# A change to a kernel

A Trainium2 kernel in raw Bass. Each change is traced through the code before it is run; then its result is given, and at the end why.

## The inputs

From the reference program:

~~~python
kernel_name = 'mk_decoder_preln_d1_seqx_r4_b1fb13'
~~~

The reference program's inputs, by name, type and shape:

~~~text
x: float32 [16, 128, 512]
ctx_2048: float32 [16, 128, 512]
mask_BxS2_ik0: int32 [16, 128]
L0_attn_Wqkv: float32 [512, 1536]
L0_attn_bqkv: float32 [1536]
L0_attn_Wo: float32 [512, 512]
L0_attn_bo: float32 [512]
L0_xattn_Wq: float32 [512, 512]
L0_xattn_bq: float32 [512]
L0_xattn_Wk: float32 [512, 512]
L0_xattn_bk: float32 [512]
L0_xattn_Wv: float32 [512, 512]
L0_xattn_bv: float32 [512]
L0_xattn_Wo: float32 [512, 512]
L0_xattn_bo: float32 [512]
L0_xattn_ln_gamma: float32 [512]
L0_xattn_ln_beta: float32 [512]
L0_xattn_residual_scale: float32 []
L0_ffn_gate_weight: float32 [64, 512]
L0_ffn_Wg: float32 [64, 352, 512]
L0_ffn_Wu: float32 [64, 352, 512]
L0_ffn_Wd: float32 [64, 512, 352]
L0_ffn_Sg: float32 [704, 512]
L0_ffn_Su: float32 [704, 512]
L0_ffn_Sd: float32 [512, 704]
~~~

## The kernel

This version passes the check below. Parts that the changes do not touch are left out, as marked.

~~~python
import concourse.bass as bass
from concourse import mybir
import math
from contextlib import ExitStack
F32 = mybir.dt.float32
F32R = mybir.dt.float32r
BF16 = mybir.dt.bfloat16
F16 = mybir.dt.float16
I32 = mybir.dt.int32
U32 = mybir.dt.uint32
ALU = mybir.AluOpType
ACT = mybir.ActivationFunctionType
AX = mybir.AxisListType.X
P = 128
BATCH, SEQ, H = 16, 128, 512
T = BATCH * SEQ
KC = H // P
# ... lines 18 to 22 left out
E, TOPK, GROUPS, TOPG = 64, 6, 8, 3
GSIZE = E // GROUPS
CAP = 192
SLOTS = E * CAP
# ... lines 27 to 32 left out
def matmul3(pe, out, a, b, first, last):
    (ah, al), (bh, bl) = a, b
    pe.matmul(out, al, bh, start=first, stop=False)
    pe.matmul(out, ah, bl, start=False, stop=False)
    return pe.matmul(out, ah, bh, start=False, stop=last)
def transpose4(pe, bank, src, ident):
    for c in range(KC):
        ins = pe.transpose(bank[:, c * P:(c + 1) * P], src[:, c * P:(c + 1) * P], ident)
# ... lines 41 to 56 left out
        self.eng, self.sem, self.n = eng, sem, 0
# ... lines 58 to 68 left out
def self_uses():
    proj = [("qk", 0, i) for i in range(2 * KC)] + [("v", 0)]
    ex = [[("x", t) for t in range(b, 2 * XQ, 2)] for b in range(2)]
    for t in range(BATCH):
        one, two = self_extra(t)
        proj += [one] if one else []
# ... lines 75 to 87 left out
def self_phase(nc, x_in, pieces, bqkv, bo, out_x, stage, ident, kept, ctx_in, bk, bq, ahead_pieces, early):
    with ExitStack() as ctx:
# ... lines 90 to 94 left out
        def sem(name):
            sems.append(nc.alloc_semaphore("s_" + name))
            return sems[-1]
        def ring(make, name, n, *a):
            return [make(f"{name}{b}", *a) for b in range(n)]
        proj_use, ex_use = self_uses()
        W = XQ * P
        wi = kept["wqk"]
        wv = kept["wv"]
# ... lines 104 to 112 left out
        x_sb = kept["v"][0:3]
        xn = kept["v"][3:5]
# ... lines 115 to 117 left out
        xT = kept["xT"]
        qkT = kept["qkT"]
        cx_sb = kept["x"]
# ... lines 121 to 151 left out
        s_pj = sem("projection_in_psum")
# ... lines 153 to 190 left out
        def bank_of(use):
            return proj_use[use] % 2
        def filled(use):
            return proj_use[use] + 1
        def emptied(use):
            return proj_use[use] // 2 + 1
# ... lines 197 to 288 left out
        def _(pool):
# ... lines 290 to 299 left out
            chain.link(pool.tensor_scalar(bias_qk[:, 0:KC], bias_qk[:, 0:KC], SCALE, None, ALU.mult))
# ... lines 301 to 310 left out
            def attn_lo(t):
                pool.wait_ge(s_ah, t + 1)
                if t:
                    pool.wait_ge(s_pj, filled(("o", t - 1)))
# ... lines 315 to 337 left out
            for t in range(BATCH):
# ... lines 339 to 353 left out
                if t == 13:
                    pool.wait_ge(s_bk, 32)
                    pool.tensor_scalar(kept["bias_q"][:], kept["bias_q"][:], SCALE, None, ALU.mult).then_inc(s_bqs, 1)
# ... lines 357 to 360 left out
        def _(act):
# ... lines 362 to 365 left out
            act.dma_start(kept["bias_k"][:], bk.rearrange("(c p) -> p c", p=P),
                          allow_slow_non_contiguous=True).then_inc(s_bk, 16)
            act.dma_start(kept["bias_q"][:], bq.rearrange("(c p) -> p c", p=P),
                          allow_slow_non_contiguous=True).then_inc(s_bk, 16)
            def ctx_hi(m):
                act.wait_ge(s_kv[KC + m % 2], 16 * (m // 2 + 1))
                act.wait_ge(s_pj, filled(("v", 3 * XQ - 1) if m < XQ else ("cv", XQ - 1)))
# ... lines 373 to 376 left out
            def cross_x_hi(m):
                act.wait_ge(s_cxt, m + 1)
                act.wait_ge(s_pj, filled(("v", BATCH - 1)))
                act.activation(xT[1][0][:, :, m * P:(m + 1) * P], ex[(m + 1) % 2][:].rearrange("p (k s) -> p k s", k=KC),
                               ACT.Copy).then_inc(s_cxh, 1)
            def kv_hi(n):
                hi, _ = cross_weight(n)
                act.wait_ge(s_kv[n % KC], 16 * (n // KC + 1))
                act.wait_ge(s_pj, filled(("qk", QUADS - 1, 2 * KC - 1) if n < 2 * KC else ("v", BATCH - 1)))
                act.activation(hi, stage[:, n % KC, :], ACT.Copy).then_inc(s_kh, 1)
            def unit_out(use):
# ... lines 388 to 391 left out
                act.wait_ge(s_pj, filled(use))
                if kind == "ck":
                    act.wait_ge(s_sc, 3 * XQ)
                    act.activation(qkT[0][:, i, :], pj[bank_of(use)][:], ACT.Identity,
                                   bias=kept["bias_k"][:, i:i + 1]).then_inc(s_pr[bank_of(use)], 1)
                elif kind == "cq":
                    act.wait_ge(s_sc, BATCH)
                    act.activation(qkT[1][:, i, :], pj[bank_of(use)][:], ACT.Identity, bias=kept["bias_q"][:, i:i + 1],
                                   scale=SCALE).then_inc(s_pr[bank_of(use)], 1)
                else:
                    act.wait_ge(s_xt, BATCH)
                    act.activation(kept["v"][i][:], pj[bank_of(use)][:], ACT.Copy).then_inc(s_pr[bank_of(use)], 1)
# ... lines 404 to 411 left out
            def qk_out(q, i):
                use = ("qk", q, i)
                act.wait_ge(s_pj, filled(use))
                if q >= 2:
                    act.wait_ge(s_sc, XQ * (q - 1))
                act.activation(qkT[q % 2][:, i, :], pj[bank_of(use)][:], ACT.Identity, bias=bias_qk[:, i:i + 1],
# ... lines 418 to 433 left out
            def attn_hi(t):
                act.wait_ge(s_er[0], exchanged(0, ("pv", t)))
                if t:
                    act.wait_ge(s_pj, filled(("o", t - 1)))
# ... lines 438 to 452 left out
            for t in range(BATCH):
                one, two = self_extra(t)
# ... lines 455 to 458 left out
                if one:
                    unit_out(one)
# ... lines 461 to 505 left out
        def _(dve):
# ... lines 507 to 517 left out
            def normed(t):
# ... lines 519 to 521 left out
                dve.tensor_scalar(xn[t % 2][:], x_sb[t % 3][:], mv[t % 2][:, 0:1], rstd[t % 2][:, 0:1], ALU.subtract,
                                  ALU.mult).then_inc(s_xn, 1)
# ... lines 524 to 537 left out
            def v_out(t):
                use = ("v", t)
                dve.wait_ge(s_pj, filled(use))
# ... lines 541 to 570 left out
            def attn_out(t):
# ... lines 572 to 575 left out
                dve.tensor_tensor(attn[:], ex[0][:], rb[:], ALU.mult).then_inc(s_er[0], 1)
            def output(t):
                use = ("o", t)
                dve.wait_ge(s_pj, filled(use))
# ... lines 580 to 637 left out
        def _(pe):
# ... lines 639 to 652 left out
            def project_qk(q, i):
# ... lines 654 to 659 left out
                ins.then_inc(s_pj, 1)
            def project_v(t):
# ... lines 662 to 667 left out
                ins.then_inc(s_pj, 1)
            def unit(use):
# ... lines 670 to 692 left out
                ins.then_inc(s_pj, 1)
            def project_out(t):
# ... lines 695 to 699 left out
                ins.then_inc(s_pj, 1)
            def scores(t):
# ... lines 702 to 707 left out
                for c in range(KC):
                    for j in range(HPC):
                        r = slice(j * HD, (j + 1) * HD)
                        ins = pe.matmul(sc[j][:, c * P:(c + 1) * P], qkT[q % 2][r, c, toks], qkT[q % 2][r, KC + c, toks],
# ... lines 712 to 748 left out
            for t in range(BATCH):
                q, r = divmod(t, XQ)
                more = q + 1 < QUADS
                if more and r == 0:
                    for b in range(2):
                        last = XQ * (q + 2) - 2 + b
                        pe.wait_ge(s_er[ex_of(last)], exchanged(ex_of(last), ("x", last)))
                one, two = self_extra(t)
                scores(t)
                if one:
                    unit(one)
# ... lines 760 to 785 left out
CROSS_GROUPS = ((0, 1), (1, 3), (3, 5), (5, 7), (7, 9), (9, 11), (11, 13), (13, 15), (15, 16))
PAIR = 2
# ... lines 788 to 801 left out
def cross_context(t):
    q, r = divmod(t, XQ)
    if q + 2 >= QUADS:
        return []
# ... lines 806 to 812 stand in the diff
    for t in range(BATCH + 2):
        units = cross_units(t)
        proj += units[0:2]
        ex[1] += [("rb", t - 1)] if 1 <= t <= BATCH else []
# ... lines 817 to 826 left out
def cross_phase(nc, x_in, ctx_in, pieces, vecs, out_x, stage, kept, early, route, ident):
    with ExitStack() as ctx:
# ... lines 829 to 833 left out
        def sem(name):
            sems.append(nc.alloc_semaphore("c_" + name))
            return sems[-1]
        def ring(make, name, n, *a):
            return [make(f"{name}{b}", *a) for b in range(n)]
        proj_use, ex_use = cross_uses()
        W = XQ * P
        NG = len(CROSS_GROUPS)
        VR, XR = 6, 4
        wk = [w[:, :, 0:H] for w in kept["wqk"]]
        wv = [w[:, :, H:2 * H] for w in kept["wqk"]]
        wq = kept["wv"]
        wo = [sb("wo_hi", [P, KC, H], F32R), sb("wo_lo", [P, KC, H], F32R)]
        gate = [sb("gate_hi", [P, KC, E], F32R), sb("gate_lo", [P, KC, E], F32R)]
        bias_q = kept["bias_q"]
        bias_k = kept["bias_k"]
# ... lines 850 to 867 left out
        iota_cap = sb("iota_cap", [P, CAP], F16)
# ... lines 869 to 871 left out
        token = sb("token", [P, BATCH])
        tbase = sb("tbase", [E, BATCH])
        x_sb = kept["x"]
        stats = ring(sb, "stats", XR, [P, 6])
        mv = ring(sb, "mv", XR, [P, 2])
        rstd = ring(sb, "rstd", XR, [P, 1])
        nmr = ring(sb, "nmr", XR, [P, 1])
        ctx_sb = [kept["qkT"][1][:, KC + b, :] for b in range(2)]
# ... lines 880 to 885 stand in the diff
        rb = sb("rb", [P, H])
        attn = sb("attn", [P, H])
        aT = [sb("aT_hi", [P, KC, P], F32R), sb("aT_lo", [P, KC, P], F32R)]
        xb = [kept["qkT"][1][:, KC + 2 + b, :] for b in range(2)]
# ... lines 890 to 898 left out
        N1 = PAIR * TOPK * E
        counted = stage[:, 0:3, :].rearrange("p a b -> p (a b)")[:, 0:N1]
        onehot = [stage[:, 0:3, :].rearrange("p a b -> p (a b)")[:, N1 + b * N1 // 2:N1 + (b + 1) * N1 // 2].bitcast(F16)
                  for b in range(2)]
        entry = sb("entry", [P, PAIR * TOPK, CAP], F16)
# ... lines 904 to 907 left out
        prob = ring(sb, "prob", 2, [P, PAIR, E])
        gmax = sb("gmax", [P, PAIR, GROUPS])
        gtop = sb("gtop", [P, PAIR, 8])
        gidx = sb("gidx", [P, PAIR, 8], U32)
        gidf = sb("gidf", [P, PAIR, 8])
        gone = sb("gone", [P, PAIR, TOPG, GROUPS])
        gmask = sb("gmask", [P, PAIR, GROUPS])
        top = sb("top", [P, PAIR, 8])
        tidx = sb("tidx", [P, PAIR, 8], U32)
        tidf = sb("tidf", [P, PAIR, 8])
        chosen = sb("chosen", [P, PAIR + 1, E], BF16)
        posn = sb("posn", [P, PAIR, E])
        count = sb("count", [P, E])
        posk = sb("posk", [P, PAIR * TOPK])
        posm = sb("posm", [P, PAIR * TOPK])
        slotf = sb("slotf", [P, PAIR * TOPK])
        lmax = sb("lmax", [E, PAIR])
        lpos = sb("lpos", [E, PAIR])
# ... lines 926 to 942 left out
        s_pj = sem("projection_in_psum")
# ... lines 944 to 950 left out
        s_var3, s_rstd3, s_xf = sem("x3_var_ready"), sem("x3_rstd_ready"), sem("xf_ready")
        s_st, s_stf = ring(sem, "x3_stored", 2), ring(sem, "xf_stored", 2)
        s_ft, s_fh, s_fl = sem("xfT_in_psum"), sem("xfT_hi_ready"), sem("xfT_lo_ready")
        s_lg, s_lm = sem("logits_in_psum"), sem("logit_max_ready")
# ... lines 955 to 960 stand in the diff
            t, k, _, m = pieces[n][1]
            hi, lo = (wo, gate)[t]
            return (hi[:, k, :], lo[:, k, :]), m
        def bank_of(use):
            return proj_use[use] % 2
        def filled(use):
            return proj_use[use] + 1
        def emptied(use):
            return proj_use[use] // 2 + 1
        def exchanged(b, use):
            return ex_use[b][use] + 1
        def group_of(t):
            return [g for g, (a, b) in enumerate(CROSS_GROUPS) if a <= t < b][0]
        def context_count(m):
            return m - 2 * XQ + 1
        before = STAGES
# ... lines 977 to 1032 left out
        def _(pool):
# ... lines 1034 to 1037 left out
            def inv_std(m):
# ... lines 1039 to 1041 left out
                pool.tensor_scalar(nmr[m % XR][:], mv[m % XR][:, 0:1], rstd[m % XR][:, 0:1], -1.0, ALU.mult,
                                   ALU.mult).then_inc(s_rstd, 1)
            def context_lo(m):
                cols = slice(m % XQ * P, (m % XQ + 1) * P)
                pool.wait_ge(s_ch, context_count(m))
                pool.wait_ge(s_pj, filled(("v", m - XQ)))
# ... lines 1048 to 1055 left out
                pool.tensor_tensor(fac[:], fac[:], minus_half[:], ALU.pow).then_inc(s_fac, 1)
            def final_rstd(t):
                pool.wait_ge(s_var3, t + 1)
                if t:
                    pool.wait_ge(s_xf, t)
# ... lines 1061 to 1076 stand in the diff
                                      compare_op=ALU.not_equal, fill=1.0 + PROB_EPS, base=0, channel_multiplier=0))
                lk(pool.memset(pick[:, 0, KC:HD], 1.0))
                lk(pool.memset(spread[:], 0.0))
                lk(pool.affine_select(out=spread[:], in_=spread[:], pattern=[[-1, KC], [-HD, HPC], [0, HD]],
                                      compare_op=ALU.not_equal, fill=1.0, base=0, channel_multiplier=1))
# ... lines 1082 to 1091 left out
                lk(pool.affine_select(out=diag_pos[:], in_=diag_pos[:], pattern=[[1, P]],
                                      compare_op=ALU.is_equal, fill=0.0, base=0, channel_multiplier=-1))
                lk(pool.memset(chosen[:, PAIR, :], 0.0))
# ... lines 1095 to 1097 left out
                lk(pool.iota(iota_cap[:], pattern=[[1, CAP]], base=0, channel_multiplier=0,
                             allow_small_or_imprecise_dtypes=True))
                lk(pool.iota(token[:], pattern=[[P, BATCH]], base=0, channel_multiplier=1,
# ... lines 1101 to 1105 left out
                lk(pool.tensor_tensor(rs[:], rs[:], rs[:], ALU.mult))
# ... lines 1107 to 1109 left out
            for t in range(BATCH):
                if t >= 2:
                    final_rstd(t - 2)
                if t >= 1:
                    residual(t - 1)
                for m in cross_context(t):
# ... lines 1116 to 1132 stand in the diff
                (hi, _), m = split_piece(n)
                if n < KC:
                    act.wait_ge(early["wo"], 16 * KC)
                else:
                    act.wait_ge(s_stage[n % STAGES], 16)
                act.activation(hi, stage[:, n % STAGES, 0:m], ACT.Copy).then_inc(s_hi, 1)
            def context_hi(m):
                cols = slice(m % XQ * P, (m % XQ + 1) * P)
                act.wait_ge(s_c[m % 2], 16 * ((m - 2 * XQ) // 2 + 1))
                act.wait_ge(s_pj, filled(("v", m - XQ)))
                act.activation(cT[0][:, :, cols], ctx_sb[m % 2].rearrange("p (k s) -> p k s", k=KC),
                               ACT.Copy).then_inc(s_ch, 1)
            def x_hi(m):
                cols = slice(m % XQ * P, (m % XQ + 1) * P)
                act.wait_ge(s_xt, m - XQ + 1)
                if m >= 2 * XQ:
                    act.wait_ge(s_pj, filled(("q", m // XQ - 1, KC - 1)))
# ... lines 1150 to 1160 left out
            def values_out(use):
                t = use[1]
                act.wait_ge(s_pj, filled(use))
# ... lines 1164 to 1166 left out
            def unit_out(use):
# ... lines 1168 to 1171 left out
                act.wait_ge(s_pj, filled(use))
# ... lines 1173 to 1188 left out
            def attn_hi(t):
                if t < 0:
                    act.wait_ge(s_bvb, 1)
                else:
                    act.wait_ge(s_er[0], exchanged(0, ("pv", t)))
                    act.wait_ge(s_pj, filled(("o", t - 1)))
# ... lines 1195 to 1200 left out
            def route_exp(t):
# ... lines 1202 to 1205 left out
                act.activation(prob[g % 2][:, t - CROSS_GROUPS[g][0], :], ex[0][:, 0:E], ACT.Exp, bias=lneg[:, t:t + 1],
# ... lines 1207 to 1213 left out
            for t in range(BATCH):
                units = cross_units(t)
                fresh = cross_fresh(t)
                late = [u for u in (cross_units(t - 1)[2:3] if t else []) if u[0] == "q" and u[2] == 0]
# ... lines 1218 to 1223 left out
                for u in late:
# ... lines 1225 to 1258 left out
        def _(dve):
# ... lines 1260 to 1271 left out
            def small_constants():
                dve.wait_ge(s_mask, 16)
                link(dve.tensor_scalar(attend[:], imask[:], 0.5, None, ALU.is_gt))
                dve.tensor_scalar(not_bias[:], attend[:], 1.0, CLIP, ALU.subtract, ALU.mult).then_inc(s_att, 1)
            def delta_eps():
                dve.wait_ge(s_const, 1)
                link(dve.reciprocal(eps_rs[:], rs[:]))
                link(dve.tensor_scalar(eps_rs[:], eps_rs[:], LN_EPS, None, ALU.mult))
# ... lines 1280 to 1304 left out
            def attn_out(t):
# ... lines 1306 to 1308 left out
                dve.tensor_tensor(attn[:], ex[0][:], rb[:], ALU.mult).then_inc(s_er[0], 1)
            def values_bias():
                use = ("o", -1)
                dve.wait_ge(s_const, 1)
                dve.wait_ge(s_pj, filled(use))
                dve.tensor_tensor(bias_out[:], pj[bank_of(use)][:], bias_out[:], ALU.add).then_inc(s_pr[bank_of(use)], 1)
                dve.wait_ge(s_pr[bank_of(use)], emptied(use))
            def output(t):
                use = ("o", t)
                dve.wait_ge(s_pj, filled(use))
# ... lines 1319 to 1323 left out
            def delta(t):
                dve.wait_ge(s_fac, t + 1)
                link(dve.scalar_tensor_tensor(dlt, dlt, mv2[:, 0:1], gamma[:], ALU.subtract, ALU.mult))
# ... lines 1327 to 1329 left out
                dve.scalar_tensor_tensor(x3[t % 2][:], dlt, fac[:, 0:1], xb[t % 2], ALU.mult, ALU.add).then_inc(s_x3, 1)
# ... lines 1331 to 1341 left out
            def rank_experts(g):
                a, b = CROSS_GROUPS[g]
# ... lines 1344 to 1348 left out
                link(dve.tensor_tensor(pr, pr, lsum[:, a:b].unsqueeze(2).broadcast_to([P, n, E]), ALU.mult))
# ... lines 1350 to 1359 left out
                for i in range(n):
                    ins = dve.tensor_tensor(gone[:, i, :, :], iota8[:].unsqueeze(1).broadcast_to([P, TOPG, GROUPS]),
                                            gidf[:, i, 0:TOPG].unsqueeze(2).broadcast_to([P, TOPG, GROUPS]), ALU.is_equal)
# ... lines 1363 to 1366 left out
                link(dve.tensor_tensor(grouped, grouped, gmask[:, 0:n, :].rearrange("p t g -> p (t g)").unsqueeze(2)
                                       .broadcast_to([P, n * GROUPS, GSIZE]), ALU.mult))
            def choose_experts(g):
                a, b = CROSS_GROUPS[g]
                n = b - a
                pr = prob[g % 2]
                hot = onehot[g % 2]
# ... lines 1374 to 1383 left out
                dve.tensor_copy(route["weight"][:, a * TOPK:b * TOPK].rearrange("p (t k) -> p t k", k=TOPK),
                                top[:, 0:n, 0:TOPK])
                if g >= 2:
                    dve.wait_ge(s_tab, g - 1)
                for i in range(n):
                    ins = dve.tensor_tensor(hot[:, i * TOPK * E:(i + 1) * TOPK * E].rearrange("p (k e) -> p k e", k=TOPK),
                                            iota64[:].unsqueeze(1).broadcast_to([P, TOPK, E]),
                                            tidf[:, i, 0:TOPK].unsqueeze(2).broadcast_to([P, TOPK, E]), ALU.is_equal)
                link(ins)
                with nc.allow_low_precision(reason="zeros and a single one are summed"):
                    for i in range(n):
                        ins = dve.tensor_reduce(chosen[:, PAIR - n + i, :], onehot[g % 2][:, i * TOPK * E:(i + 1) * TOPK * E
                                                                                          ].rearrange("p (k e) -> p e k", k=TOPK),
                                                AX, ALU.add)
                    ins.then_inc(s_choice, 1)
            def place_tokens(g):
                a, b = CROSS_GROUPS[g]
                n = b - a
                cols = slice(a * TOPK, b * TOPK)
                m = slice(0, n * TOPK)
# ... lines 1404 to 1407 left out
                dve.tensor_tensor(count[:], sc[0][:, 0, n * E:(n + 1) * E], count[:], ALU.add).then_inc(s_posr, 1)
                for i in range(n):
                    part = slice(i * TOPK * E, (i + 1) * TOPK * E)
                    ins = dve.tensor_tensor(counted[:, part].rearrange("p (k e) -> p k e", k=TOPK),
# ... lines 1412 to 1423 stand in the diff
                                         float(CAP), posm[:, m].rearrange("p (t k) -> p t k", k=TOPK), ALU.mult, ALU.add)
                link(dve.tensor_reduce(lnew[:], lpos[:, 0:n], AX, ALU.max))
                dve.tensor_copy(route["slot"][:, cols], slotf[:, m])
                dve.tensor_tensor(last_tok[:], last_tok[:], lnew[:], ALU.max)
            def enter_names(g):
                dve.wait_ge(s_tab, g + 1)
                dve.tensor_tensor(route["table"][:, 0:CAP], sc[1][0:E, 0, 0:CAP], route["table"][:, 0:CAP],
                                  ALU.add).then_inc(s_tabr, 1)
# ... lines 1432 to 1436 left out
            for t in range(BATCH):
                fresh = cross_fresh(t)
                choosing, placing, entering = ([g for g in range(NG) if group_steps(g)[s] == t] for s in range(3))
# ... lines 1440 to 1470 left out
                for g in entering:
                    enter_names(g)
# ... lines 1473 to 1477 left out
                    choose_experts(g)
                row_sums(t)
            one, two, three = range(NG - 3, NG)
            delta(BATCH - 2)
            attn_out(BATCH - 1)
            attn_lo(BATCH - 1)
            place_tokens(one)
            output(BATCH - 1)
            final_lo(BATCH - 2)
            delta(BATCH - 1)
            route_max(BATCH - 2)
            rank_experts(two)
# ... lines 1490 to 1503 stand in the diff
        def _(pe):
            def fill(use):
                if emptied(use) > 1:
                    pe.wait_ge(s_pr[bank_of(use)], emptied(use) - 1)
# ... lines 1508 to 1512 left out
            def unit(use):
# ... lines 1514 to 1532 left out
                ins.then_inc(s_pj, 1)
# ... lines 1534 to 1536 left out
            def scores(t):
# ... lines 1538 to 1545 left out
                placed, entered = ([g for g in range(NG) if group_steps(g)[s] < t] for s in (1, 2))
                if placed:
                    pe.wait_ge(s_posr, len(placed))
                if entered:
                    pe.wait_ge(s_tabr, len(entered))
# ... lines 1551 to 1580 left out
            def project_out(t):
# ... lines 1582 to 1586 left out
                ins.then_inc(s_pj, 1)
# ... lines 1588 to 1597 left out
            def positions(t, g):
                a, b = CROSS_GROUPS[g]
                n = b - a
                pe.wait_ge(s_choice, g + 1)
                if t < BATCH:
                    pe.wait_ge(s_clip, 2 * t + 1)
                elif g:
                    pe.wait_ge(s_posr, g)
                out = sc[0][:, 1, :]
                for i in range(n):
                    pe.matmul(out[0:E, i * P:(i + 1) * P], chosen[:, PAIR - n + i, :], diag_pos[:], start=True, stop=True)
                out = sc[0][:, 0, :]
                pe.matmul(out[:, 0:(n + 1) * E], before_me[:], chosen[:, PAIR - n:PAIR + 1, :].rearrange("p t e -> p (t e)"),
                          start=True, stop=False)
                for i in range(n):
                    ins = pe.matmul(out[:, (i + 1) * E:(n + 1) * E].rearrange("p (t e) -> p t e", e=E), all_ones[:],
                                    chosen[:, PAIR - n + i, :].unsqueeze(1).broadcast_to([P, n - i, E]), start=False,
                                    stop=i == n - 1)
                ins.then_inc(s_pos, 1)
# ... lines 1617 to 1631 stand in the diff
                fresh = cross_fresh(t)
                scores(t)
                if t >= 1:
                    widen(t - 1)
                for u in units[0:1]:
                    unit(u)
                for g in range(NG):
                    if group_steps(g)[1] == t:
                        positions(t, g)
# ... lines 1641 to 1644 left out
                for g in range(NG):
                    if group_steps(g)[2] == t:
                        table_part(t, g)
# ... lines 1648 to 1662 left out
                if t == 2:
                    pe.wait_ge(s_const, 1)
                sums(t)
                attend_v(t)
            one, two, three = range(NG - 3, NG)
            widen(BATCH - 1)
            positions(BATCH, one)
            turn_final(BATCH - 2)
            project_out(BATCH - 1)
# ... lines 1672 to 1679 stand in the diff
M, MCH = 352, ((0, 128), (128, 128), (256, 96))
REST = CAP - P
XP = ((1, 0, 0, 128), (2, 1, 0, 64), (3, 1, 64, 64), (3, 0, 0, 128))
XPN = len(XP)
COLS = LANES * CAP // P
# ... lines 1685 to 1688 left out
class Pair:
# ... lines 1690 to 1693 left out
    def last(self):
# ... lines 1695 to 1699 left out
def expert_phase(nc, wg_in, wu_in, wd_in, xf, table, y_out, ident, shared_in, shared_raw, shared_loaded):
    turns = E // 2
    with ExitStack() as ctx:
# ... lines 1703 to 1707 left out
        def sem(name):
            sems.append(nc.alloc_semaphore("e_" + name))
            return sems[-1]
        def two(make, name, *a):
            return [make(f"{name}{b}", *a) for b in range(2)]
        names = sb("names", [P, E * CAP // P], U32)
# ... lines 1714 to 1723 left out
        h_raw = [two(sb, f"h_raw{p}_", [P, 3, CAP]) for p in range(2)]
# ... lines 1725 to 1727 left out
        low = two(sb, "low", [P, 2, CAP])
        total = sb("total", [P, 3, 2, CAP])
# ... lines 1730 to 1758 left out
        def before(g, b, n):
            if isinstance(g.n, int) and 2 * g.n + b < n:
                return None
            if n == 1:
                return (g, 0) if b == 1 else (g.last(), 1)
            return (g.last(), b)
        @block.sync
        def _(sp):
            def load_gu(g, b, first):
                if not first:
# ... lines 1769 to 1772 left out
            def load_d(g, b, first):
                if not first:
                    sp.wait_ge(s_dr, g.n - 1)
                row = (2 * g.n + b) * M
                raw, loaded = raw_d[g.odd][b], s_ld[g.odd][b]
                sp.dma_start(raw[:, 0:2, :], wd_in[bass.ds(row, 2 * P), :].rearrange("(c p) n -> p c n", p=P)
                             ).then_inc(loaded, 16)
                sp.dma_start(raw[0:96, 2, :], wd_in[bass.ds(row + 2 * P, 96), :]).then_inc(loaded, 16)
            def store_main(g, b):
                e = 2 * g.n + b
                sp.wait_ge(s_ym, e + 1)
                sp.dma_start(y_out[bass.ds(e * CAP, P), :], y_main[b][:]).then_inc(s_stm[b], 16)
            def store_rest(g):
                sp.wait_ge(s_yr, g.n + 1)
                for b in range(2):
                    sp.dma_start(y_out[bass.ds((2 * g.n + b) * CAP + P, REST), :], y_rest[b * REST:(b + 1) * REST, :]
# ... lines 1789 to 1797 left out
            def turn(g, first, last):
                if not last:
                    if not first:
                        load_gu(g.next(), 0, False)
                    load_gu(g.next(), 1, False)
                if not first:
                    store_main(g.last(), 0)
                if not last:
                    for b in range(2):
                        load_d(g.next(), b, first)
                if not first:
                    store_main(g.last(), 1)
                    store_rest(g.last())
# ... lines 1811 to 1822 left out
        def _(pool):
            def gather(g, part):
# ... lines 1825 to 1830 left out
                if not isinstance(n, int):
                    pool.tensor_tensor(carry[:], xones[:], xones[:], ALU.mult)
# ... lines 1833 to 1870 left out
        def _(act):
# ... lines 1872 to 1890 left out
            def low_part(g, b, c):
                n, m = MCH[c][1], (b + c) % 2
                act.wait_ge(s_gu, 3 * (2 * g.n + b) + c + 1)
                act.activation(low[m][0:n], gu[m][0:n, :, CAP:2 * CAP], ACT.Copy).then_inc(s_low, 1)
# ... lines 1895 to 1910 left out
            def half(g, b, last):
                f = before(g, b, 2)
                if f is not None:
                    main_out(*f)
                if b == 0:
                    x_hi(g, 1)
# ... lines 1917 to 1933 stand in the diff
                hidden_hi(g, b, 2)
            gu_hi(pair(0), 0, 0)
            gu_hi(pair(0), 0, 1)
            x_hi(pair(0), 0)
# ... lines 1938 to 1948 left out
        def _(dve):
# ... lines 1950 to 1957 left out
            def sums(g, b, c):
                n, m = MCH[c][1], (b + c) % 2
                dve.wait_ge(s_low, 3 * (2 * g.n + b) + c + 1)
                dve.tensor_tensor(total[0:n, c], gu[m][0:n, :, 0:CAP], low[m][0:n], ALU.add).then_inc(s_sum, 1)
            def hidden(g, b, c):
                n, e = MCH[c][1], 2 * g.n + b
                h = h_raw[g.odd][b][0:n, c, :]
                dve.wait_ge(s_silu, 3 * e + c + 1)
                dve.tensor_tensor(h, total[0:n, c, 1, :], h, ALU.mult).then_inc(s_mul, 1)
# ... lines 1967 to 1978 left out
            def half(g, b, first, last):
                if b == 1 and not first:
                    rest_out(g.last())
                if b == 0:
                    x_lo(g, 1)
                elif not last:
                    x_lo(g.next(), 0)
                more = not (last and b == 1)
                sums(g, b, 0)
                if more:
                    gu_lo(*nxt(g, b), 0)
                hidden(g, b, 0)
                sums(g, b, 1)
                if more:
# ... lines 1993 to 2000 stand in the diff
            dve.tensor_copy(by_pair[:, :, 0], turned[0][:, :, 0])
            dve.tensor_copy(by_pair[0:REST, :, 1], turned[1][0:REST, :, 0])
            dve.tensor_copy(by_pair[REST:P, :, 1], turned[1][REST:P, :, 1])
            dve.tensor_copy(by_pair[:, :, 2], turned[2][:, :, 1]).then_inc(s_names, 1)
# ... lines 2005 to 2017 left out
        def _(pe):
# ... lines 2019 to 2026 left out
            def gate_up(g, b):
# ... lines 2028 to 2030 left out
                toks = slice(b * CAP, (b + 1) * CAP)
                for c, (m, n) in enumerate(MCH):
                    if not (isinstance(g.n, int) and 3 * e + c < 2):
                        pe.wait_ge(s_sum, 3 * e + c - 1)
                    for w, bank in ((wg, gu[(b + c) % 2][:, 0]), (wu, gu[(b + c) % 2][:, 1])):
                        for k in range(KC):
                            pe.matmul(bank[0:n, 0:2 * CAP], w[b][0][:, k, m:m + n], xT[:, :, k, toks], start=k == 0,
                                      stop=False)
                            ins = pe.matmul(bank[0:n, 0:CAP], w[b][1][:, k, m:m + n], xT[:, 0, k, toks], start=False,
# ... lines 2040 to 2052 left out
            def down_rest(g):
# ... lines 2054 to 2058 left out
                for c, (_, n) in enumerate(MCH):
                    for b in range(2):
                        ins = pe.matmul(dn_rest[b * REST:(b + 1) * REST, :], h_raw[g.odd][b][0:n, c, P:CAP],
# ... lines 2062 to 2068 left out
            def turn(g, first, last):
                gate_up(g, 0)
                if not first:
                    down_main(g.last(), 1)
                    down_rest(g.last())
                if not last:
                    turn_tokens(g.next(), 0, 2)
                gate_up(g, 1)
                if not last:
# ... lines 2078 to 2086 left out
def shared_phase(nc, raw, loaded, xf, x3, y_in, out, weight, slot, ident):
    quads = BATCH // QT
    with ExitStack() as ctx:
# ... lines 2090 to 2094 left out
        def sem(name):
            sems.append(nc.alloc_semaphore("h_" + name))
            return sems[-1]
# ... lines 2098 to 2106 left out
        yk = two(sb, "yk", [P, TOPK * H])
        acc = two(sb, "acc", [P, H])
        o_sb = two(sb, "o", [P, H])
        idx = two(sb, "idx", [P, TOPK], U32)
        w_t = two(sb, "w_t", [P, TOPK])
# ... lines 2112 to 2122 left out
        s_yk = [[sem(f"rows_gathered{b}_{k}") for k in range(TOPK)] for b in range(2)]
# ... lines 2124 to 2138 left out
        per_tile = 1 + TOPK
        @block.sync
        def _(sp):
            def load_xf(q):
                sp.dma_start(xf_sb[:], xf[bass.ds(q * QT * P, QT * P), :].rearrange("(t p) h -> p t h", p=P)).then_inc(s_xf, 16)
            def load_x3(q, t, first):
                b = t % 2
                if not first:
# ... lines 2147 to 2155 left out
            def turn(q, last):
                if not last:
                    sp.wait_ge(s_t, QT * (q + 1))
                    load_xf(q + 1)
                for t in range(QT):
                    store(q, t)
                    if not (last and t >= QT - 2):
# ... lines 2163 to 2170 left out
        def _(pool):
            pool.memset(ones[:], 1.0).then_inc(s_ones, 1)
            pool.wait_ge(s_ones, 1)
            def gather(q, t, first):
                b = t % 2
                n = q * (QT // 2) + t // 2
                if not first:
                    pool.wait_ge(s_acc[b], TOPK * n)
                pool.tensor_copy(idx[b][:], slot[:, bass.ds((q * QT + t) * TOPK, TOPK)]).then_inc(s_idx[b], 1)
                pool.wait_ge(s_idx[b], n + 1)
                if not isinstance(q, int):
                    pool.tensor_tensor(carry[b][:], ones[:], ones[:], ALU.mult)
                for k in range(TOPK):
# ... lines 2184 to 2192 left out
        def _(act):
# ... lines 2194 to 2205 left out
            def turn(q, last):
# ... lines 2207 to 2212 left out
                if not last:
# ... lines 2214 to 2222 left out
        def _(dve):
# ... lines 2224 to 2234 left out
            def routed(q, t, ks):
                b = t % 2
                n = q * (QT // 2) + t // 2
                if ks[0] == 0:
                    dve.wait_ge(s_x3[b], 16 * (n + 1))
                    dve.tensor_copy(w_t[b][:], weight[:, bass.ds((q * QT + t) * TOPK, TOPK)]).then_inc(s_wt[b], 1)
                    dve.wait_ge(s_wt[b], n + 1)
                for k in ks:
                    dve.wait_ge(s_yk[b][k], 16 * (n + 1))
                    dve.scalar_tensor_tensor(acc[b][:], yk[b][:, k * H:(k + 1) * H], w_t[b][:, k:k + 1], acc[b][:],
                                             ALU.mult, ALU.add).then_inc(s_acc[b], 1)
                    dve.wait_ge(s_acc[b], TOPK * n + k + 1)
            def finish(q, t, first):
# ... lines 2248 to 2250 left out
                if not first:
                    dve.wait_ge(s_st[b], 16 * n)
                dve.tensor_tensor(o_sb[b][:], dn[b][:], acc[b][:], ALU.add).then_inc(s_o[b], 1)
            def turn(q, first, last):
                for c, (_, n) in enumerate(SCH):
                    dve.wait_ge(s_silu, len(SCH) * q + c + 1)
                    if not (first and c < 2):
                        dve.wait_ge(s_hl, len(SCH) * q + c - 1)
                    dve.tensor_tensor(h_raw[c % 2][0:n, :], up[c % 2][0:n, :], act_g[c % 2][0:n, :], ALU.mult).then_inc(s_mul, 1)
                    if c >= 1:
                        hidden_lo(q, c - 1, first)
                    if 1 <= c <= 4 and not first:
                        early = (c - 1) // 2
                        routed(q, early, range(3 * ((c - 1) % 2), 3 * ((c - 1) % 2) + 3))
                hidden_lo(q, len(SCH) - 1, first)
                if not last:
                    x_lo(q + 1)
                for t in range(QT):
                    if t >= 2 or first:
                        routed(q, t, range(TOPK))
                    finish(q, t, first and t < 2)
            def hidden_lo(q, c, first):
# ... lines 2273 to 2284 left out
        def _(pe):
            def turn_tokens(q, first):
# ... lines 2287 to 2292 left out
            def hidden(q, first):
                pe.wait_ge(s_tl, QT * (q + 1))
                for c, (m, n) in enumerate(SCH):
                    if not (first and c < 2):
                        pe.wait_ge(s_mul, len(SCH) * q + c - 1)
                    for w, bank in ((sg, gt[c % 2]), (su, up[c % 2])):
                        for k in range(KC):
                            ins = matmul3(pe, bank[0:n, :], (w[0][:, k, m:m + n], w[1][:, k, m:m + n]),
                                          (xT[0][:, k, :], xT[1][:, k, :]), k == 0, k == KC - 1)
                    ins.then_inc(s_gu, 1)
            def down(q, first):
                pe.wait_ge(s_hl, len(SCH) * (q + 1))
                for t in range(QT):
                    if not (first and t < 2):
# ... lines 2307 to 2314 left out
            def turn(q, first, last):
                hidden(q, first)
                if not last:
                    turn_tokens(q + 1, False)
                if first:
                    pe.wait_ge(s_wl, len(pieces))
                down(q, first)
# ... lines 2322 to 2345 left out
def build(nc, a, out):
    with ExitStack() as ctx:
        ident = ctx.enter_context(nc.sbuf_tensor("ident", [P, P], F32))
        weight = ctx.enter_context(nc.sbuf_tensor("weight", [P, BATCH * TOPK], F32))
        slot = ctx.enter_context(nc.sbuf_tensor("slot", [P, BATCH * TOPK], U32))
# ... lines 2351 to 2353 left out
        table = ctx.enter_context(nc.sbuf_tensor("table", [E, CAP + P - REST], F32))
# ... lines 2355 to 2361 left out
        with ExitStack() as attention:
# ... lines 2363 to 2365 left out
            kept = dict(wqk=[sb("wqk_hi", [P, KC, 2 * H], F32R), sb("wqk_lo", [P, KC, 2 * H], F32R)],
                        wv=[sb("wv_hi", [P, KC, H], F32R), sb("wv_lo", [P, KC, H], F32R)],
                        xT=[[sb(f"xT{b}_hi", [P, KC, XQ * P], F32R), sb(f"xT{b}_lo", [P, KC, XQ * P], F32R)] for b in range(2)],
                        qkT=[sb(f"qkT{b}", [P, 2 * KC, XQ * P]) for b in range(2)],
                        v=[sb(f"v{i}", [P, H]) for i in range(5)], x=[sb(f"x{i}", [P, H]) for i in range(XQ)],
                        bias_k=sb("bias_k", [P, KC]), bias_q=sb("bias_q", [P, KC]))
            self_phase(nc, a['x'], self_pieces, a['L0_attn_bqkv'], a['L0_attn_bo'], x1, stage, ident, kept,
                       a['ctx_2048'], a[n + 'bk'], a[n + 'bq'], ahead_pieces, early)
            cross_phase(nc, x1, a['ctx_2048'], cross_pieces,
                        [a[n + k] for k in ('bq', 'bk', 'bv', 'bo', 'ln_gamma', 'ln_beta', 'residual_scale')], x3,
                        stage, kept, early, dict(mask=a['mask_BxS2_ik0'], xf=xf, table=table, weight=weight, slot=slot),
                        ident)
        shared_loaded = nc.alloc_semaphore("shared_weights_loaded")
        with ExitStack() as kept:
            shared_raw = [kept.enter_context(nc.sbuf_tensor(name, shape, F32)) for name, shape in
# ... lines 2381 to 2399 left out
~~~

## The check

Each version is built for the chip and then run in the instruction-level simulator with its race detector on. The run must end, and the outputs must be finite and agree with the reference within bounds. A version can fail by a data race, a semaphore race, a deadlock, NaN or inf, wrong values, a read of memory that it has not written, or a refusal by the build. The simulator fills memory that was never written with NaN and refuses most reads of bytes that still belong to an earlier tile.

## Change 1, to the kernel above

~~~diff
--- before.py
+++ after.py
@@ -806,7 +806,7 @@
     return [XQ * (q + 2) + s for s in ((), (), (0, 1), (2, 3))[r]]
 def group_steps(g):
     last = CROSS_GROUPS[g][1] - 1
-    return last + 3, last + 4, last + 5
+    return last + 3, last + 4, last + 6
 def cross_uses():
     proj = []
     ex = [[], []]
@@ -880,6 +880,8 @@
         cT, xT = kept["xT"]
         qT = kept["qkT"][1][:, 0:KC, :]
         kT = [kept["qkT"][0][:, b * KC:(b + 1) * KC, :] for b in range(2)]
+        late_entry = kept["qkT"][0][:, 0:KC, :].rearrange("p k n -> p (k n)")[:, 0:(PAIR + 1) * TOPK * CAP // 2].bitcast(
+            F16).rearrange("p (k s) -> p k s", s=CAP)
         v_sb = kept["v"] + [sb("v5", [P, H])]
         prT = sb("prT", [P, HPC, KC, P])
         rinv = sb("rinv", [P, P])
@@ -955,6 +957,7 @@
         s_choice, s_pos, s_posr = sem("choice_ready"), sem("positions_in_psum"), sem("positions_read")
         s_bo, s_bvb = sem("bias_out_ready"), sem("bias_v_spread")
         s_posk, s_entry = sem("slots_of_tokens_ready"), sem("table_entries_ready")
+        s_late = sem("late_entries_ready")
         s_tab, s_tabr = sem("table_part_in_psum"), sem("table_part_read")
         s_dve, s_pool = sem("dve_step"), sem("pool_step")
         def split_piece(n):
@@ -1061,16 +1064,16 @@
                 lk(pool.tensor_tensor(rstd3[:], mv3[:, 1:2], eps[:], ALU.add))
                 lk(pool.tensor_tensor(rstd3[:], rstd3[:], minus_half[:], ALU.pow))
                 pool.tensor_scalar(nmr3[:], mv3[:, 0:1], rstd3[:, 0:1], -1.0, ALU.mult, ALU.mult).then_inc(s_rstd3, 1)
-            def table_entries(g):
+            def table_entries(g, i):
                 a, b = CROSS_GROUPS[g]
                 pool.wait_ge(s_posk, g + 1)
                 if g:
                     pool.wait_ge(s_tab, g)
-                for i in range(b - a):
-                    for k in range(i * TOPK, (i + 1) * TOPK):
-                        ins = pool.tensor_scalar(entry[:, k, :], iota_cap[:], posk[:, k:k + 1], token[:, a + i:a + i + 1],
-                                                 ALU.is_equal, ALU.mult)
-                ins.then_inc(s_entry, 1)
+                for k in range(i * TOPK, (i + 1) * TOPK):
+                    ins = pool.tensor_scalar(entry[:, k, :], iota_cap[:], posk[:, k:k + 1], token[:, a + i:a + i + 1],
+                                             ALU.is_equal, ALU.mult)
+                if i == b - a - 1:
+                    ins.then_inc(s_entry, 1)
             def constants():
                 lk(pool.memset(pick[:], 0.0))
                 lk(pool.affine_select(out=pick[:], in_=pick[:], pattern=[[-1, KC], [1, HD]],
@@ -1116,17 +1119,18 @@
                     context_lo(m)
                 for m in cross_fresh(t + 1):
                     inv_std(m)
-                for g in range(NG):
-                    if group_steps(g)[1] == t:
-                        table_entries(g)
                 if t >= 1:
                     delta_factor(t - 1)
+                for g in range(NG - 3):
+                    for i in range(CROSS_GROUPS[g][1] - CROSS_GROUPS[g][0]):
+                        if group_steps(g)[1] + i == t:
+                            table_entries(g, i)
             final_rstd(BATCH - 2)
             residual(BATCH - 1)
             delta_factor(BATCH - 1)
             final_rstd(BATCH - 1)
-            for g in range(NG - 3, NG):
-                table_entries(g)
+            for i in range(PAIR):
+                table_entries(NG - 3, i)
         @block.scalar
         def _(act):
             def split_hi(n):
@@ -1412,12 +1416,20 @@
                                             onehot[g % 2][:, part].rearrange("p (k e) -> p k e", k=TOPK),
                                             posn[:, i, :].unsqueeze(1).broadcast_to([P, TOPK, E]), ALU.mult)
                 link(ins)
+                late = g >= NG - 2
                 if g:
-                    dve.wait_ge(s_entry, g)
+                    dve.wait_ge(s_entry, min(g, NG - 2))
                 dve.tensor_reduce(posk[:, m], counted[:, 0:n * TOPK * E].rearrange("p (a e) -> p a e", e=E), AX,
                                   ALU.add).then_inc(s_posk, 1)
                 link(dve.tensor_tensor(lpos[:, 0:n], lmax[:, 0:n], tbase[:, a:b], ALU.add))
                 dve.wait_ge(s_posk, g + 1)
+                if late:
+                    dve.wait_ge(s_pj, len(proj_use))
+                    first = (g - NG + 2) * PAIR * TOPK
+                    for k in range(n * TOPK):
+                        ins = dve.tensor_scalar(late_entry[:, first + k, :], iota_cap[:], posk[:, k:k + 1],
+                                                token[:, a + k // TOPK:a + k // TOPK + 1], ALU.is_equal, ALU.mult)
+                    ins.then_inc(s_late, 1)
                 dve.tensor_scalar(posm[:, m], posk[:, m], float(CAP - 1), None, ALU.min)
                 link(dve.scalar_tensor_tensor(lpos[:, 0:n], lmax[:, 0:n], 0.0, lpos[:, 0:n], ALU.is_gt, ALU.mult))
                 dve.scalar_tensor_tensor(slotf[:, m].rearrange("p (t k) -> p t k", k=TOPK), tidf[:, 0:n, 0:TOPK],
@@ -1490,14 +1502,12 @@
             final_lo(BATCH - 1)
             choose_experts(two)
             route_max(BATCH - 1)
-            enter_names(one)
             place_tokens(two)
             rank_experts(three)
             choose_experts(three)
-            enter_names(two)
             place_tokens(three)
             enter_names(three)
-            dve.wait_ge(s_tabr, NG)
+            dve.wait_ge(s_tabr, NG - 2)
             link(dve.tensor_copy(route["table"][:, CAP - 1:CAP], last_tok[:]))
             dve.tensor_copy(route["table"][:, CAP:CAP + P - REST], route["table"][:, 0:P - REST])
         @block.tensor
@@ -1617,15 +1627,20 @@
             def table_part(t, g):
                 a, b = CROSS_GROUPS[g]
                 out = sc[1][0:E, 0, 0:CAP]
-                pe.wait_ge(s_entry, g + 1)
+                late = g >= NG - 2
+                if late:
+                    pe.wait_ge(s_late, g - NG + 3)
+                else:
+                    pe.wait_ge(s_entry, g + 1)
                 if t < BATCH:
                     pe.wait_ge(s_clip, 2 * t + 2)
                 if g:
-                    pe.wait_ge(s_tabr, g)
+                    pe.wait_ge(s_tabr, min(g, NG - 3))
                 hot = onehot[g % 2]
                 for k in range((b - a) * TOPK):
-                    ins = pe.matmul(out, hot[:, k * E:(k + 1) * E], entry[:, k, :], start=k == 0,
-                                    stop=k == (b - a) * TOPK - 1)
+                    row = late_entry[:, (g - NG + 2) * PAIR * TOPK + k, :] if late else entry[:, k, :]
+                    ins = pe.matmul(out, hot[:, k * E:(k + 1) * E], row, start=k == 0 and not late,
+                                    stop=k == (b - a) * TOPK - 1 and g not in (NG - 3, NG - 2))
                 ins.then_inc(s_tab, 1)
             for t in range(BATCH):
                 units = cross_units(t)
@@ -1672,8 +1687,8 @@
             logits(BATCH - 2)
             turn_final(BATCH - 1)
             logits(BATCH - 1)
+            positions(BATCH, two)
             table_part(BATCH, one)
-            positions(BATCH, two)
             table_part(BATCH, two)
             positions(BATCH, three)
             table_part(BATCH, three)
@@ -1917,17 +1932,17 @@
                 elif not last:
                     x_hi(g.next(), 0)
                 more = not (last and b == 1)
+                low_part(g, b, 0)
                 if more:
                     gu_hi(*nxt(g, b), 0)
-                low_part(g, b, 0)
                 silu(g, b, 0)
+                low_part(g, b, 1)
                 if more:
                     gu_hi(*nxt(g, b), 1)
-                low_part(g, b, 1)
                 hidden_hi(g, b, 0)
                 silu(g, b, 1)
+                low_part(g, b, 2)
                 d_hi(g, b, 0)
-                low_part(g, b, 2)
                 hidden_hi(g, b, 1)
                 silu(g, b, 2)
                 d_hi(g, b, 1)
@@ -1993,8 +2008,8 @@
                     gu_lo(*nxt(g, b), 1)
                 hidden(g, b, 1)
                 sums(g, b, 2)
+                hidden(g, b, 2)
                 d_lo(g, b)
-                hidden(g, b, 2)
             dve.wait_ge(s_nT, 1)
             by_pair = names[:].rearrange("p (g j) -> p g j", j=COLS)
             turned = [gu[0][:, 0, j * E:(j + 1) * E].rearrange("p (g b) -> p g b", b=2) for j in range(COLS)]
~~~

### Trace

1. The hunks in order.
- `group_steps`: third step goes from `last + 5` to `last + 6`.
- `late_entry`: an F16 view over `kept["qkT"][0][:, 0:KC, :]`, 18 rows of 192.
- `s_late`: a new semaphore.
- Pool `table_entries(g, i)`: one tile per call; `s_entry` incremented on the group's last tile.
- Pool loop: entries after `delta_factor`, for g below NG-3, tile i at step `[1] + i`; the tail makes only group NG-3.
- `place_tokens`: groups NG-2 and NG-1 build entries on the DVE into `late_entry`; wait `min(g, NG-2)` on `s_entry`.
- DVE tail: `enter_names(one)` and `(two)` removed; final `s_tabr` wait becomes NG-2.
- `table_part`: late groups wait `s_late`, wait `min(g, NG-3)` on `s_tabr`, and accumulate onto group NG-3 in `sc[1]`.
- PE tail: `positions(BATCH, two)` moves ahead of `table_part(BATCH, one)`.
- Expert ACT and DVE: `low_part` earlier, `hidden(g, b, 2)` before `d_lo`.

2. Numbers for the steps. `CROSS_GROUPS` has nine pairs, so NG = 9, with one, two, three = 6, 7, 8. The `last` values for g0 to g8 are 0, 2, 4, 6, 8, 10, 12, 14, 15. The triples now are g0 (3,4,6), g1 (5,6,8), g2 (7,8,10), g3 (9,10,12), g4 (11,12,14), g5 (13,14,16), g6 (15,16,18). BATCH is 16, so the loops `for t in range(BATCH)` end at t = 15. Before the change g5 had third step 15, the last trip.

3. Question: who issues `table_part` for g5? The PE loop is `for t in range(BATCH)`, and inside it `if group_steps(g)[2] == t: table_part(t, g)`. For g5 that needs t = 16, which never comes. The PE tail runs `widen(15)`, `positions(16, 6)`, `turn_final(14)`, `project_out(15)`, `logits(14)`, `turn_final(15)`, `logits(15)`, `positions(16, 7)`, `table_part(16, 6)`, `table_part(16, 7)`, `positions(16, 8)`, `table_part(16, 8)`. Group 5 is absent. Some loop-body lines (1648 to 1662) are left out, but the printed condition issued g5 at t = 15 before, so no second call for it is implied there.

4. DVE side of the same group. `choosing, placing, entering` are lists with `group_steps(g)[s] == t` for t in 0..15, so `enter_names(5)` is not in the loop. After the loop the printed calls that take a group are `place_tokens(one)`, `rank_experts(two)`, `choose_experts(two)`, `place_tokens(two)`, `rank_experts(three)`, `choose_experts(three)`, `place_tokens(three)`, `enter_names(three)`. Group 5 is never entered. The count intended by the final wait `s_tabr >= NG - 2 = 7` is g0 to g5 plus three; the code issues g0 to g4 plus three, which is 6.

5. Semaphore trace. `s_tab` is incremented once per `table_part`. Through t = 15 the parts are g0 at 6, g1 at 8, g2 at 10, g3 at 12, g4 at 14: `s_tab` = 5.
- Pool, t = 14: `table_entries(5, 0)` waits `s_posk >= 6` and `s_tab >= 5`; both can be met. At t = 15 `table_entries(5, 1)` gives `s_entry` = 6.
- Pool tail: `table_entries(NG - 3, 0)` is group 6, with `if g: pool.wait_ge(s_tab, g)`, that is `s_tab >= 6`. It stands at 5.
- PE tail: `table_part(16, 6)` is not late, so it runs `pe.wait_ge(s_entry, 7)`. The seventh increment comes only from Pool's `table_entries(6, 1)`, which stands behind the `s_tab >= 6` wait.
- So PE waits on Pool and Pool waits on PE. Nothing else printed increments either one.

6. Other engines at that point. `choose_experts(7)` on the DVE runs `dve.wait_ge(s_tab, g - 1)` with g = 7: `s_tab >= 6`, also unmet. Even with Pool released, `table_part(16, 6)` would wait `s_tabr >= min(6, 6) = 6` while five `enter_names` have run. Three independent waits fall short by one, all from the same missing part.

7. Could an increment elsewhere make up the count? The printed `s_tab` increment stands at the end of `table_part` and the printed `s_tabr` increment in `enter_names`; the waits equal the group number exactly. No spare increment appears.

8. Question: does an earlier trip stop or race first? Entry is a single buffer. At t = 6 Pool's `table_entries(1, 0)` waits `s_tab >= 1`, met by `table_part(0)` on PE at t = 6, which itself waits `s_entry >= 1` (Pool t = 4) and `s_clip >= 14`. Group 0 has one tile, so its increment falls at i = 0. In the middle, g2 enters its entries at 8 and 9, and `table_part(2)` at 10 waits `s_entry >= 3`; `place_tokens(3)` at 10 waits `s_entry >= 3` before rewriting `posk`. `onehot[g % 2]` of g2 is rewritten by `choose_experts(4)` at step 11, after `s_tab >= 3`, the part at step 10. These close.

9. `scores(t)` counts entered groups with `group_steps(g)[2] < t`: at t = 15 that is g0 to g4, `s_tabr >= 5`, which the five issued `enter_names` supply. The loop itself does not hang on this count.

10. New operand legality. `late_entry` takes (2+1)*6*192/2 = 1728 fp32 words of the 4*512 = 2048 in the slice, so it fits, and bitcasts to 3456 F16, 18 rows of 192. Its use begins in `place_tokens(7)`, after `s_pj >= len(proj_use)`; the DVE stands at `choose_experts(7)` before that, so the lines are never reached. The write goes from the DVE to SBUF, and the matmul reads F16 as `entry` does.

11. Accumulation in `sc[1]`: group 6 starts, 7 and 8 add with `start=False`. PSUM adds where the written bit is set, so the form holds in itself, provided no other start hits that bank between; `positions` writes `sc[0]`. Never reached either. The expert-phase reorder also lies beyond the hang.

12. Weighing. The certain finding is the missing `table_part(5)` and `enter_names(5)`: step 16 lies outside `range(16)`, and the tails do not pick it up. `s_tab` stops at 5, Pool asks 6, PE asks `s_entry` 7, DVE asks `s_tab` 6. This holds on every schedule. No earlier fault was found in the loop. The forecast is a deadlock at the end of the cross phase.

Verdict before the run: it deadlocks (chance of passing: 3 in 100).

### Result

The version deadlocked.

~~~text
DeadlockException: Deadlock detected!
simulate(): machine quiescent with 21 timeline(s) still parked — deadlock:
  core 0 I-5059: parked on SemWait { wait: SyncWait { sync_type: semaphore, id: 173, ant_name: Some("c_table_part_in_psum"), wait_mode: sem_ge_imm, wait_value: Some(6), wait_reg: None }, receive_overhead_ns: 35 }
  core 0 I-5586: parked on SemWait { wait: SyncWait { sync_type: semaphore, id: 164, ant_name: Some("c_logit_max_ready"), wait_mode: sem_ge_imm, wait_value: Some(16), wait_reg: None }, receive_overhead_ns: 4 }
  core 0 I-6785: parked on SemWait { wait: SyncWait { sync_type: semaphore, id: 173, ant_name: Some("c_table_part_in_psum"), wait_mode: sem_ge_imm, wait_value: Some(6), wait_reg: None }, receive_overhead_ns: 7 }
[cut]
~~~

## Trying a fix

Steps 3 to 7 found this fault. The first and third printed waits, for `c_table_part_in_psum` at 6, are the `s_tab` waits of Pool's group 6 and of `choose_experts(7)`, likely in that order. The wait for `c_logit_max_ready` at 16 follows, as `route_max(BATCH - 1)` stands behind the latter. The message is cut. A repair must supply both halves of group 5.

~~~diff
--- before.py
+++ after.py
@@ -1495,4 +1495,5 @@
             attn_lo(BATCH - 1)
             place_tokens(one)
+            enter_names(one - 1)
             output(BATCH - 1)
             final_lo(BATCH - 2)
@@ -1683,4 +1684,5 @@
             widen(BATCH - 1)
             positions(BATCH, one)
+            table_part(BATCH - 1, one - 1)
             turn_final(BATCH - 2)
             project_out(BATCH - 1)
~~~

The PE tail now raises `s_tab` to 6 after Pool's trip 15 supplies `s_entry` 6. That frees Pool and `choose_experts(7)`; `enter_names(5)` brings `s_tabr` to 6 before group 6 starts its sum, and group 8's entry makes 7. The first argument BATCH - 1 keeps the wait for clip 32. The main risks are left-out waits around `delta_factor(14)`, and the late-entry view and the three-group sum in `sc[1]`, which have not run before. Chance of passing: 85 in 100.

The patched version passed the check.

The run bears out the two added calls together: the hang is gone and the late-entry path passes in the simulator; the patched version was not run on a chip. The fault is cured and nothing of the change is given up. The argument `BATCH - 1` adds a wait for `s_clip` at 32 that the other tail calls do without, and no run shows a need for it. No other group needs a call. No run tested the expert-phase reorder alone.

## Why change 1 failed

The rule comes from the code: a wait needs as many increments as it names, so each group needs one `table_part`, and groups 0 to 5 need one `enter_names` each, either in the trips up to 15 or in the tails; groups 6 to 8 add into one sum and share `enter_names(three)`. Before the change group 5's third step was 15, the last trip, and this alone kept the tails from having to name it.

A chip would be harmed too (not run). The increment is missing on every schedule, and the Trainium skill's page on debugging hangs lists unsatisfiable semaphore waits as a cause.

The trace in hindsight. The forecast was right, and step 3 decided it.

Step 5, "So PE waits on Pool and Pool waits on PE", is false, as is step 12's "PE asks `s_entry` 7". PE never gets to `table_part(16, 6)`. The moved `positions(BATCH, two)` stands before it and waits `s_choice` at 8; the eighth increment comes from `choose_experts(two)`, stopped at `s_tab` 6. Pool and the DVE both wait on the missing part.

Step 6's `s_tabr` wait is on that same unreached call, so its "Three independent waits" is false: of the three only the two on `s_tab` are reached, and releasing Pool alone would not bring PE there.

Steps 3 and 7 partly rested on left-out lines; the parked waits at 6 settle that doubt for `table_part`. Step 7's "the waits equal the group number exactly" is too broad: `choose_experts` waits `g - 1` and `enter_names` waits `g + 1`. The passing run of the patched version shows no fault behind the late-entry path in the simulator.

To carry over. When a step offset in a pipelined schedule grows, list each group's new step against the loop's last trip, and check that the tail issues every step pushed past it on each engine (here PE and the DVE).
